# A change to a kernel

A Trainium2 kernel in raw Bass. Each change is traced through the code before it is run; then its result is given, and at the end why.

## The inputs

From the reference program:

~~~python
kernel_name = 'mk_adaln_d2_jaxref_r4_f7faf7'
~~~

The reference program's inputs, by name, type and shape:

~~~text
L0_attn_x: float32 [8, 512, 256]
L0_attn_Wqkv: float32 [768, 256]
L0_attn_Wproj: float32 [256, 256]
L0_attn_bproj: float32 [256]
L0_ffn_centroids: float32 [8, 256]
L0_ffn_ln_g: float32 [8, 256]
L0_ffn_ln_b: float32 [8, 256]
L0_ffn_w1: float32 [8, 1024, 256]
L0_ffn_b1: float32 [8, 1024]
L0_ffn_w2: float32 [8, 256, 1024]
L0_ffn_b2: float32 [8, 256]
L0_c: float32 [8, 256]
L0_wmod: float32 [256, 1536]
L1_attn_Wq: float32 [256, 256]
L1_attn_Wk: float32 [256, 256]
L1_attn_Wv: float32 [256, 256]
L1_attn_Wfc: float32 [256, 256]
L1_ffn_Wg: float32 [256, 8]
L1_ffn_W1: float32 [8, 256, 512]
L1_ffn_W2: float32 [8, 512, 256]
L1_c: float32 [8, 256]
L1_wmod: float32 [256, 1536]
~~~

## The kernel

This version passes the check below. Parts that the changes do not touch are left out, as marked.

~~~python
from contextlib import ExitStack
import numpy as np
import concourse.bass as bass
from concourse import mybir
ALU = mybir.AluOpType
ACT = mybir.ActivationFunctionType
AX = mybir.AxisListType
F32 = mybir.dt.float32
I32 = mybir.dt.int32
U32 = mybir.dt.uint32
P = 128
B, S, D = 8, 512, 256
T = B * S
NT = T // P
TB = S // P
C = D // P
H, HD = 16, 16
E = 8
F0, F1 = 1024, 512
NTILE = NT + E - 1
CAP = T // E
LN_EPS = 1e-5
ATT_EPS = 1e-6
PROB_BITS = 30
SA, CA, GA, SB_, CB, GB = range(6)
def constants():
    p = np.arange(P)
    ident = np.eye(P)
    before = (p[:, None] < p[None, :])
    ones = np.ones((P, P))
    blocks = (p[:, None] // HD == p[None, :] // HD)
    iota_e = np.tile(np.arange(E) - E, (P, 1))
    restart = np.tile((np.arange(E * NT) % NT != 0), (P, 1))
    tile_no = np.tile(np.arange(NTILE + 1), (P, 1))
    return np.concatenate([ident, before, ones, blocks, iota_e, restart, tile_no], 1).astype(np.float32)
def other_token():
    own = (np.arange(P)[:, None] // 16 % 2 == np.arange(32)[None, :] // 16)
    return np.where(own, 0.0, -1e30).astype(np.float32)
N_CONST = 4 * P + E + E * NT + NTILE + 1
def two_layer_kernel(nc, a, dbg=None):
    ctx = ExitStack()
    with ctx:
        def sbuf(name, cols, dt=F32):
            return ctx.enter_context(nc.sbuf_tensor(name, [P, cols], dt))
        def sem(name):
            return ctx.enter_context(nc.semaphore(name))
        x = sbuf("x", NT * D)
        rows = sbuf("rows", NT * D)
        wlo = sbuf("wlo", 16384)
        whi = sbuf("whi", 16384)
        cst = sbuf("cst", N_CONST)
        vs = sbuf("vs", TB * C * (P + 1))
        key = sbuf("key", NT * E)
        slot_i = sbuf("slot_i", NT, I32)
        weight = sbuf("weight", NT)
        modT = sbuf("modT", 2 * 12 * B)
        tile_expert = sbuf("tile_expert", NTILE + 1, I32)
        st = sbuf("st", TB * 6)
        mv = sbuf("mv", TB * 2)
        rstd = sbuf("rstd", TB)
        small = sbuf("small", 64)
        eps_t = sbuf("eps_t", 1)
        idx = [sbuf(f"idx{i}", 1, I32) for i in range(2)]
        psall = ctx.enter_context(nc.psum_tensor("psall", [P, 8 * 512], F32))
        ps = [psall[:, i * 512:(i + 1) * 512] for i in range(8)]
        x3 = x[:, :].rearrange("p (t d) -> p t d", d=D)
        rows3 = rows[:, :].rearrange("p (t d) -> p t d", d=D)
        key3 = key[:, :].rearrange("p (t e) -> p t e", e=E)
        modT4 = modT[:, :].rearrange("p (l j b) -> p l j b", l=2, b=B)
        vs4 = vs[:, :].rearrange("p (k c n) -> p k c n", k=TB, c=C)
        ident, before, ones, blocks = (cst[:, i * P:(i + 1) * P] for i in range(4))
        iota_e = cst[:, 4 * P:4 * P + E]
        restart = cst[:, 4 * P + E:4 * P + E + E * NT]
        tile_no = cst[:, N_CONST - NTILE - 1:N_CONST]
        mean_of = mv[:, :].rearrange("p (k s) -> p k s", s=2)[:, :, 0]
        var_of = mv[:, :].rearrange("p (k s) -> p k s", s=2)[:, :, 1]
        class Carve:
            def __init__(self, region):
                self.region, self.at = region, 0
            def __call__(self, cols, dt=F32):
                ap = self.region[:, self.at:self.at + cols]
                self.at += cols
                assert self.at <= self.region.shape[1], self.at
                return ap if dt is F32 else ap.bitcast(dt)
        mod_d = nc.dram_tensor("mod_rows", [B, 2 * 6 * D], F32).ap()
        slots_in = nc.dram_tensor("slots_in", [NTILE * P, D], F32).ap()
        slots_out = nc.dram_tensor("slots_out", [NTILE * P, D], F32).ap()
        s_x, s_cst, s_w1, s_w2, s_wa, s_modbc = (sem(n) for n in ("s_x", "s_cst", "s_w1", "s_w2", "s_wa", "s_modbc"))
        s_zero, s_scat, s_l1w, s_bias = (sem(n) for n in ("s_zero", "s_scat", "s_l1w", "s_bias"))
        class Chain:
            def __init__(self, eng, name):
                self.eng, self.sem, self.base, self.n, self.off = eng, sem(name), 0, 0, 0
            def put(self, ins):
                ins.then_inc(self.sem, 1)
                self.n += 1
                return ins
            def sync(self):
                self.eng.wait_ge(self.sem, self.off + (self.base + self.n))
            def do(self, ins):
                self.put(ins)
                self.sync()
            def loop(self, i, per):
                self.base, self.n, self.off, self.per = self.base + self.n, 0, i * per, per
            def end(self, times):
                assert self.n == self.per, f"marks in the body: {self.n}, not {self.per}"
                self.base, self.n, self.off = self.base + self.n * times, 0, 0
        def settle(eng):
            eng.nop(nofuse=True)
        def bc_mid(ap, n):
            return ap.unsqueeze(1).broadcast_to([ap.shape[0], n, ap.shape[1]])
        def bc_last(ap, n):
            return ap.unsqueeze(2).broadcast_to([ap.shape[0], ap.shape[1], n])
# ... lines 113 to 122 left out
        with nc.Block() as block:
# ... lines 124 to 141 left out
            def _(eng):
# ... lines 143 to 149 left out
                eng.tensor_tensor(cT, cT, sgm, ALU.mult).then_inc(s_sc, 1)
# ... lines 151 to 160 left out
                for part in (GA, GB):
                    g = mr3[0:B, :, part, :]
                    ch.put(eng.tensor_scalar(gs3, g, 0.0, 2.0, ALU.is_ge, ALU.mult))
                    ch.do(eng.scalar_tensor_tensor(ga3, g, -1.0, g, ALU.mult, ALU.max))
                    ch.do(eng.tensor_scalar(ga3, ga3, 0.25, None, ALU.max))
                    ch.do(eng.scalar_tensor_tensor(g, gs3, -1.0, ga3, ALU.add, ALU.mult))
                eng.memset(small[:, 0:1], 0.0).then_inc(s_mr, 1)
# ... lines 168 to 191 left out
        def normalize(eng, ch, outs, ins):
            ch.do(eng.reciprocal(rstd[:, :], rstd[:, :]))
            for k, (o, i) in enumerate(zip(outs, ins)):
                last = eng.tensor_scalar(o, i, mv[:, 2 * k:2 * k + 1], rstd[:, k:k + 1], ALU.subtract, ALU.mult)
# ... lines 196 to 204 left out
        hT = cv(C * S).rearrange("p (c n) -> p c n", c=C)
# ... lines 206 to 211 left out
        oT = fk.rearrange("p (c n) -> p c n", c=C)
        rr = vs[:, 0:0]
        tg = nb3
        kvm = [key[:, 0:0]] * 2
        extra = sbuf("extra", 4 * P)
# ... lines 217 to 223 left out
        names = ("mv std n nT hT q kv eq ek phiq phik kvo kvm att oT pr xa mv2 std2 h hTT hT2 aff affc gp mv3 std3 n2")
        ev = {n: sem("a_" + n) for n in names.split()}
        with nc.Block() as block:
# ... lines 227 to 236 left out
            def _(eng):
# ... lines 238 to 242 left out
                with eng.Fori(0, B) as b:
                    ch.loop(b, 30)
                    xt = [x3[:, bass.ds(b * TB + k, 1), :].rearrange("p o d -> p (o d)") for k in range(TB)]
                    nbk = [nb3[:, k, :] for k in range(TB)]
                    stats(eng, ch, xt).then_inc(ev["mv"], 1)
                    eng.wait_ge(ev["std"], b + 1)
                    normalize(eng, ch, nbk, xt).then_inc(ev["n"], 1)
# ... lines 250 to 260 left out
                    for c in range(C):
                        eng.tensor_tensor(kvm[c], ps[2 + c][:, 0:P], blocks, ALU.mult)
                        last = eng.tensor_scalar(ksm[c], blocks, ps[2 + c][:, P:P + 1], None, ALU.mult)
# ... lines 264 to 269 left out
                    for c in range(C):
                        last = eng.tensor_tensor(oT[:, c, :], ps[c][:, :], nb[:, c * S:(c + 1) * S], ALU.mult)
                    last.then_inc(ev["oT"], 1)
                    eng.wait_ge(ev["oT"], b + 1)
                    eng.wait_ge(ev["pr"], b + 1)
# ... lines 275 to 278 left out
                    def mb(j):
                        return modbc[:, bass.ds(b, 1), j, :].broadcast_to([P, TB, D])
                    xb = x3[:, bass.ds(b * TB, TB), :]
                    ch.do(eng.tensor_tensor(nb3, nb3, mb(0), ALU.mult))
                    ch.do(eng.tensor_tensor(xb, xb, nb3, ALU.add))
                    stats(eng, ch, xt).then_inc(ev["mv2"], 1)
                    eng.wait_ge(ev["std2"], b + 1)
                    ch.put(normalize(eng, ch, nbk, xt))
                    ch.sync()
                    ch.do(eng.tensor_tensor(nb3, nb3, mb(1), ALU.mult))
                    eng.tensor_tensor(nb3, nb3, mb(2), ALU.add).then_inc(ev["h"], 1)
# ... lines 290 to 299 left out
                    ch.do(eng.tensor_tensor(nb3, nb3, mb(3), ALU.mult))
# ... lines 301 to 304 left out
            def _(eng):
                with eng.Fori(0, B) as b:
# ... lines 307 to 310 left out
                    eng.wait_ge(ev["nT"], b + 1)
                    settle(eng)
                    for c in range(C):
                        last = eng.activation(hT[:, c, :], ps[c][:, :], ACT.Identity, scale=mT(CA, c), bias=mT(SA, c))
                    last.then_inc(ev["hT"], 1)
# ... lines 316 to 323 left out
                    eng.wait_ge(ev["mv2"], b + 1)
# ... lines 325 to 328 left out
                    for c in range(C):
                        last = eng.activation(hT[:, c, :], ps[c][:, :], ACT.Copy)
                    last.then_inc(ev["hT2"], 1)
            @block.tensor
            def _(eng):
                eng.wait_ge(s_cst, 16)
                eng.wait_ge(s_wa, 64)
                with eng.Fori(0, B) as b:
# ... lines 337 to 340 left out
                    last.then_inc(ev["nT"], 1)
                    eng.wait_ge(ev["hT"], b + 1)
                    for j in range(C):
                        for c in range(C):
                            last = eng.matmul(ps[2 + j][:, :], wqkv[:, c, j * P:(j + 1) * P], hT[:, c, :], start=c == 0, stop=c == C - 1)
                    last.then_inc(ev["q"], 1)
                    for k in range(TB):
                        for c in range(C):
                            last = eng.matmul(ps[4 + k][:, :], hT[:, c, k * P:(k + 1) * P], wqkv[:, c, D:3 * D], start=c == 0, stop=c == C - 1)
# ... lines 350 to 361 left out
                    eng.wait_ge(ev["oT"], b + 1)
                    for k in range(TB):
                        for c in range(C):
                            last = eng.matmul(ps[6 + k // 2][:, (k % 2) * D:(k % 2 + 1) * D], oT[:, c, k * P:(k + 1) * P], wproj[:, c, :],
                                              start=c == 0, stop=c == C - 1)
                    last.then_inc(ev["pr"], 1)
# ... lines 368 to 373 left out
                    for k in range(TB):
                        for c in range(C):
                            last = eng.matmul(ps[2][:, k * E:(k + 1) * E], hT[:, c, k * P:(k + 1) * P], cent[:, c, :], start=c == 0, stop=c == C - 1)
# ... lines 377 to 393 left out
        def prefix_dve(eng, ch):
            ch.do(eng.tensor_copy(tt.rearrange("p (e t) -> p e t", e=E), ps[1][:, 0:NT * E].rearrange("p (t e) -> p e t", e=E)))
            ch.do(eng.tensor_tensor_scan(incl, restart, tt, 0.0, ALU.mult, ALU.add))
            ch.do(eng.tensor_tensor(tt, incl, tt, ALU.subtract))
            ch.do(eng.tensor_tensor(te(rank), te(ps[0][:, 0:NT * E]), et_as_te(tt), ALU.add))
        def choose(eng, ch):
            ch.do(eng.tensor_reduce(mx, key3, AX.X, ALU.max))
            ch.do(eng.tensor_tensor(te(eqx), key3, bc_last(mx, E), ALU.is_ge))
            ch.do(eng.tensor_tensor(te(eqx), te(eqx), bc_mid(iota_e, NT), ALU.mult))
            ch.do(eng.tensor_reduce(amin, te(eqx), AX.X, ALU.min))
            return eng.tensor_tensor(te(onehot), bc_mid(iota_e, NT), bc_last(amin, E), ALU.is_equal)
        def place(eng, ch):
# ... lines 406 to 410 left out
            ch.do(eng.tensor_tensor_scan(tiles_incl, ones[:, 0:E], tiles_f, 0.0, ALU.mult, ALU.add))
            ch.do(eng.tensor_tensor(tiles_f, tiles_incl, tiles_f, ALU.subtract))
            ch.do(eng.tensor_scalar(tiles_f, tiles_f, float(P), None, ALU.mult))
            ch.do(eng.tensor_tensor(te(rank), te(rank), bc_mid(tiles_f, NT), ALU.add))
            ch.do(eng.tensor_tensor(rank, rank, onehot, ALU.mult))
# ... lines 416 to 427 left out
        with nc.Block() as block:
            @block.vector
            def _(eng):
# ... lines 431 to 434 left out
                eng.memset(small[:, 0:1], 0.0).then_inc(p_plan, 1)
# ... lines 436 to 450 left out
        class Tile:
            def __init__(self, i, at):
                self.j, self.par, self.pairs = i * 2 + at, at % 2, i + at // 2
# ... lines 454 to 456 left out
        def pipeline(eng, stages, head, count=NTILE):
            def step(i, at):
                for lag, stage in stages:
                    if not isinstance(i, int) or 0 <= at - lag < count:
                        stage(Tile(i, at - lag))
            for at in range(head):
                step(0, at)
# ... lines 464 to 467 left out
            for at in range(head + 2 * pairs, count + max(lag for lag, _ in stages)):
                step(0, at)
        def expert_stage(tag, cv, w_up, w_down, nf, prep_in, hidden_act, finish, waits):
# ... lines 471 to 485 left out
            with nc.Block() as block:
                @block.sync
                def _(eng):
                    waits(eng, "sync")
                    def load(t):
                        if t.after(2):
                            eng.wait_ge(e_["tin"], t.j - 1)
                        eng.dma_start(xin[t.par], in_d[bass.ds(t.j, 1)].rearrange("o p d -> p (o d)")).then_inc(s_in[t.par], 16)
                    pipeline(eng, [(0, load)], head)
                @block.gpsimd
                def _(eng):
                    def store(t):
                        eng.wait_ge(e_["out"], t.j + 1)
                        eng.dma_start(out_d[bass.ds(t.j, 1)].rearrange("o p d -> p (o d)"), fout[t.par]).then_inc(s_st[t.par], 16)
                    pipeline(eng, [(3, store)], head)
                    for par in range(2):
                        eng.wait_ge(s_st[par], 16 * ((NTILE + 1 - par) // 2))
                @block.tensor
                def _(eng):
                    waits(eng, "tensor")
                    def turn_in(t):
                        eng.wait_ge(s_in[t.par], (t.pairs + 1) * 16)
                        if t.after(1):
                            eng.wait_ge(e_["inT"], t.j)
                        for c in range(C):
                            last = eng.transpose(b_in[:, c * P:(c + 1) * P], xin[t.par][:, c * P:(c + 1) * P], ident)
                        last.then_inc(e_["tin"], 1)
                    def up(t):
# ... lines 514 to 517 left out
                        for n in range(nbank):
                            for c in range(C):
                                last = eng.matmul(b_up[n][:, :], inT[t.par][:, c * P:(c + 1) * P],
# ... lines 521 to 523 left out
                    def turn(t):
# ... lines 525 to 527 left out
                        for f in range(nf):
                            last = eng.transpose(b_tr[f // 4][:, (f % 4) * P:(f % 4 + 1) * P], hid[t.par][:, f * P:(f + 1) * P], ident)
                        last.then_inc(e_["tr"], 1)
                    def down(t):
# ... lines 532 to 535 left out
                        for f in range(nf):
                            last = eng.matmul(b_dn[t.par][:, 0:D], hidT[t.par][:, f * P:(f + 1) * P],
# ... lines 538 to 542 left out
                def _(eng):
                    waits(eng, "scalar")
                    def act_in(t):
# ... lines 546 to 550 left out
                        prep_in(eng, e, inT[t.par], b_in).then_inc(e_["inT"], 1)
                    def act_hidden(t):
# ... lines 553 to 557 left out
                        hidden_act(eng, e, hidT[t.par], b_tr).then_inc(e_["act"], 1)
                    pipeline(eng, [(0, act_in), (2, act_hidden)], head)
                @block.vector
                def _(eng):
                    waits(eng, "vector")
                    def copy_hidden(t):
# ... lines 564 to 566 left out
                        for n in range(nbank):
                            last = eng.tensor_copy(hid[t.par][:, n * 512:(n + 1) * 512], b_up[n][:, :])
                        last.then_inc(e_["hid"], 1)
                    def out_rows(t):
                        e = expert_of(eng, t)
                        eng.wait_ge(e_["dn"], t.j + 1)
                        if t.after(2):
                            eng.wait_ge(s_st[t.par], t.pairs * 16)
                        finish(eng, e, fout[t.par], b_dn[t.par]).then_inc(e_["out"], 1)
                    pipeline(eng, [(1, copy_hidden), (3, out_rows)], head)
        cv = Carve(rows)
        g0T = cv(C * E).rearrange("p (c e) -> p c e", c=C)
        be0T = cv(C * E).rearrange("p (c e) -> p c e", c=C)
        b1T = cv(F0 // P * E).rearrange("p (f e) -> p f e", e=E)
        b2bc = cv(E * D).rearrange("p (e d) -> p e d", e=E)
        def waits0(eng, who):
            if who == "sync":
                eng.dma_start(whi[:, :], a["w2"]).then_inc(s_w2, 16)
                eng.dma_start(g0T, a["ln_gT"]).then_inc(s_bias, 16)
                eng.dma_start(be0T, a["ln_bT"]).then_inc(s_bias, 16)
                eng.dma_start(b1T, a["b1T"]).then_inc(s_bias, 16)
                eng.dma_start(b2bc, a["b2"].unsqueeze(0).broadcast_to([P, E, D])).then_inc(s_bias, 16)
            else:
                eng.wait_ge(s_bias, 64)
                if who == "tensor":
                    eng.wait_ge(s_w1, 16)
                    eng.wait_ge(s_w2, 16)
        def prep0(eng, e, dst, bank):
            for c in range(C):
                last = eng.activation(dst[:, c * P:(c + 1) * P], bank[:, c * P:(c + 1) * P], ACT.Identity,
                                      scale=g0T[:, c, bass.ds(e, 1)], bias=be0T[:, c, bass.ds(e, 1)])
            return last
        def relu0(eng, e, dst, banks):
            for f in range(F0 // P):
                last = eng.activation(dst[:, f * P:(f + 1) * P], banks[f // 4][:, (f % 4) * P:(f % 4 + 1) * P], ACT.Relu,
                                      bias=b1T[:, f, bass.ds(e, 1)])
            return last
        def finish0(eng, e, dst, bank):
            return eng.tensor_tensor(dst, bank[:, 0:D], b2bc[:, bass.ds(e, 1), :].rearrange("p o d -> p (o d)"), ALU.add)
        expert_stage("f0", cv, wlo[:, :].rearrange("p (e c n) -> p e c n", e=E, c=C),
                     whi[:, :].rearrange("p (e f n) -> p e f n", e=E, n=D), F0 // P, prep0, relu0, finish0, waits0)
        GR = P // 8
        cv = Carve(whi)
        modbc = cv(B * 4 * D).rearrange("p (b j d) -> p b j d", b=B, d=D)
        wqkv1 = cv(C * 3 * D).rearrange("p (c n) -> p c n", c=C)
        wfc = cv(C * D).rearrange("p (c n) -> p c n", c=C)
        wg = cv(C * E).rearrange("p (c e) -> p c e", c=C)
        mask = cv(32)
        ebd = [cv(GR * P).rearrange("p (g n) -> p g n", g=GR) for _ in range(2)]
        hTk, oTk, n1 = cv(D), cv(D), cv(D)
        qkT = cv(4 * P)
        cw = Carve(wlo)
        qk16 = [cw(4 * 8 * P).rearrange("p (n t) -> p n t", n=4 * 8) for _ in range(2)]
        qg = [cw(H * P).rearrange("p (t h) -> p t h", t=P) for _ in range(2)]
        h1s, h1T, tmp1, tmp2 = cw(D), cw(D), cw(D), cw(D)
        vp = [cw(GR * (HD + 1)).rearrange("p (g n) -> p g n", g=GR) for _ in range(2)]
        sc = [cw(GR * 32).rearrange("p (g n) -> p g n", n=32) for _ in range(2)]
        fin = [vs[:, 0:D], vs[:, D:2 * D]]
        vrow, orow = vs[:, 2 * D:3 * D], vs[:, 3 * D:4 * D]
        oc = extra[:, 0:D].rearrange("p (g d) -> p g d", g=GR)
        ln1, ln2 = ((small[:, o:o + 6], small[:, o + 6:o + 8], small[:, o + 8:o + 9]) for o in (0, 16))
        mx1, rs1 = small[:, 32:48], small[:, 48:64]
        b_s = psall[:, 0:4 * 512].rearrange("p (g n) -> p g n", g=GR)
        b_qk, b_turn, b_o, b_v = ps[4], ps[5], ps[6], ps[7]
        b_pv = b_o[:, 0:GR * (HD + 1)].rearrange("p (g n) -> p g n", g=GR)
        b_lg = b_o[:, 480:480 + E]
        b_pr = b_v[:, D:2 * D]
        qk_d = [nc.dram_tensor(f"qk_turn{i}", [4 * P, P], F32).ap() for i in range(2)]
        v_d = nc.dram_tensor("v_turn", [NT, P, D], F32).ap()
        o_d = [nc.dram_tensor(f"o_turn{i}", [P, D], F32).ap() for i in range(2)]
        class Token:
            def __init__(self, i, at):
                self.t, self.par, self.pairs, self.b = i * 4 + at, at % 2, i * 2 + at // 2, i + at // 4
                self.static = isinstance(i, int)
            def after(self, n):
                return not self.static or self.t >= n
            def wait(self, eng, s, ahead):
                if self.after(-ahead):
                    count = self.t + (ahead + 1)
                    eng.wait_ge(s, min(count, NT) if self.static else count)
        def token_pipeline(eng, stages):
            head = 12
            def step(i, at):
                for lags, stage in stages:
                    tokens = [Token(i, at - lag) if not isinstance(i, int) or 0 <= at - lag < NT else None for lag in lags]
                    if any(tokens):
                        stage(*tokens)
            stages = [(lags if isinstance(lags, tuple) else (lags,), stage) for lags, stage in stages]
            for at in range(head):
                step(0, at)
            with eng.Fori(0, (NT - head) // 4) as i:
                for k in range(4):
# ... lines 659 to 665 stand in the diff
        s_vone, s_ebz = sem("s_vone"), sem("s_ebz")
        with nc.Block() as block:
            @block.sync
            def _(eng):
                eng.dma_start(wqkv1, a["wqkv1"]).then_inc(s_wa, 16)
                eng.dma_start(wfc, a["wfc"]).then_inc(s_wa, 16)
# ... lines 672 to 682 stand in the diff
                    eng.dma_start(qk16[t.par][0:HD], qk_d[t.par].rearrange("(n d) t -> d n t", d=HD)).then_inc(s_qld, 16)
                def load_v(t):
                    if t.after(2):
                        eng.wait_ge(c_["pv"], t.t - 1)
                    else:
                        eng.wait_ge(s_vone, 1)
# ... lines 689 to 702 stand in the diff
                eng.memset(vp[1][:, :, HD:HD + 1], 1.0).then_inc(s_vone, 1)
                eng.memset(ebd[0], 0.0)
                eng.memset(ebd[1], 0.0).then_inc(s_ebz, 1)
                eng.wait_ge(s_wa, 128)
                def gather(t):
                    if t.after(2):
                        eng.wait_ge(c_["f"], t.t - 1)
                    eng.tensor_copy(idx[t.par][:, :], slot_i[:, bass.ds(t.t, 1)]).then_inc(c_["gi"], 1)
                    eng.wait_ge(c_["gi"], t.t + 1)
                    settle(eng)
                    eng.indirect_dma_start(fin[t.par], None, slots_out, bass.IndirectOffsetOnAxis(idx[t.par][:, :].bitcast(U32), 0),
                                           bounds_check=NTILE * P - 1, oob_is_err=False).then_inc(s_gat[t.par], 16)
                def mask_scores(t):
                    eng.wait_ge(c_["comp"], t.t + 1)
                    s3 = sc[t.par]
                    eng.tensor_tensor(s3, s3, bc_mid(mask, GR), ALU.add).then_inc(c_["msk"], 1)
                token_pipeline(eng, [(5, mask_scores), (0, gather)])
            @block.vector
            def _(eng):
                ch = {}
                eng.wait_ge(s_modbc, 128)
                s_d = {n: sem("cd_" + n) for n in "t1 x1 b1 t2 x2 b2 n2a n2b mx rc".split()}
                def then(t, name, ins):
                    ins.then_inc(s_d[name], 1)
                    eng.wait_ge(s_d[name], t.t + 1)
                def xt(t):
                    return x3[:, bass.ds(t.t, 1), :].rearrange("p o d -> p (o d)")
                def mb(t, j):
                    return modbc[:, bass.ds(t.b, 1), j, :].rearrange("p o d -> p (o d)")
                def moments(t, ln, names, done):
                    settle(eng)
                    then(t, names, eng.bn_stats(ln[0], xt(t)))
                    settle(eng)
                    eng.bn_aggr(ln[1], ln[0]).then_inc(c_[done], 1)
                def add_experts(t):
                    eng.wait_ge(s_gat[t.par], t.pairs * 16 + 16)
                    then(t, "t1", eng.scalar_tensor_tensor(tmp1, fin[t.par], weight[:, bass.ds(t.t, 1)], mb(t, 0), ALU.mult, ALU.mult))
                    eng.tensor_tensor(xt(t), xt(t), tmp1, ALU.add).then_inc(c_["f"], 1)
                    eng.wait_ge(c_["f"], t.t + 1)
# ... lines 742 to 748 stand in the diff
                    eng.wait_ge(c_["rs1"], t.t + 1)
                    if t.after(1):
                        eng.wait_ge(c_["nT"], t.t)
                    eng.tensor_scalar(n1, xt(t), ln1[1][:, 0:1], ln1[2], ALU.subtract, ALU.mult).then_inc(c_["n"], 1)
                def norm2(t):
                    eng.wait_ge(c_["rs2"], t.t + 1)
                    if t.after(1):
                        eng.wait_ge(c_["h1r"], t.t)
                        eng.wait_ge(c_["tH"], t.t)
                    then(t, "n2a", eng.tensor_scalar(h1s, xt(t), ln2[1][:, 0:1], ln2[2], ALU.subtract, ALU.mult))
                    then(t, "n2b", eng.tensor_tensor(h1s, h1s, mb(t, 2), ALU.mult))
                    eng.tensor_tensor(h1s, h1s, mb(t, 3), ALU.add).then_inc(c_["h"], 1)
                def keep_logits(t):
                    eng.wait_ge(c_["lg"], t.t + 1)
                    settle(eng)
                    eng.tensor_copy(key3[:, bass.ds(t.t, 1), :].rearrange("p o e -> p (o e)"), b_lg).then_inc(c_["key"], 1)
                def sub_max(t):
                    s3 = sc[t.par]
                    eng.wait_ge(c_["msk"], t.t + 1)
                    then(t, "mx", eng.tensor_reduce(mx1, s3, AX.X, ALU.max))
                    eng.tensor_tensor(s3, s3, bc_last(mx1, 32), ALU.subtract).then_inc(c_["sub"], 1)
                def turn_exp(t):
                    eng.wait_ge(c_["ex"], t.t + 1)
                    if t.after(2):
                        eng.wait_ge(c_["pv"], t.t - 1)
                    else:
                        eng.wait_ge(s_ebz, 1)
                    for q in range(4):
                        rows_q = slice(32 * q, 32 * q + 32)
                        last = eng.transpose(ebd[t.par][rows_q, :, 32 * q:32 * q + 32], sc[t.par][rows_q])
                    last.then_inc(c_["et"], 1)
                def divide(t):
                    eng.wait_ge(c_["pv"], t.t + 1)
                    if t.after(1):
# ... lines 783 to 789 stand in the diff
                s_l = [sem("ca_l1"), sem("ca_l2")]
                eng.preload_act_table_set("natural_log_exp_and_others")
                def rstd_of(t, n, ln, mv_name, done):
                    eng.wait_ge(c_[mv_name], t.t + 1)
                    eng.activation(ln[2], ln[1][:, 1:2], ACT.Ln, bias=eps_t[:, :]).then_inc(s_l[n], 1)
                    eng.wait_ge(s_l[n], t.t + 1)
                    eng.activation(ln[2], ln[2], ACT.Exp, scale=-0.5).then_inc(c_[done], 1)
                def rstd1(t):
                    rstd_of(t, 0, ln1, "mv1", "rs1")
                def rstd2(t):
                    rstd_of(t, 1, ln2, "mv2", "rs2")
                def shift_h(t):
                    eng.wait_ge(c_["nT"], t.t + 1)
                    if t.after(1):
                        eng.wait_ge(c_["qkv"], t.t)
                    settle(eng)
                    for c in range(C):
                        last = eng.activation(hTk[:, c * P:(c + 1) * P], b_turn[:, c * P:(c + 1) * P], ACT.Identity,
                                              scale=modT4[:, 1, 2 * CA + c, bass.ds(t.b, 1)], bias=modT4[:, 1, 2 * SA + c, bass.ds(t.b, 1)])
                    last.then_inc(c_["hT"], 1)
                def copy_oT(t):
                    eng.wait_ge(c_["tO"], t.t + 1)
                    if t.after(1):
                        eng.wait_ge(c_["pr"], t.t)
                    eng.activation(oTk, b_turn[:, D:2 * D], ACT.Copy).then_inc(c_["oT"], 1)
                def compact(t):
                    eng.wait_ge(c_["ss"], t.t + 1)
                    t.wait(eng, c_["et"], -2)
                    for q in range(4):
                        rows_q = slice(32 * q, 32 * q + 32)
                        last = eng.activation(sc[t.par][rows_q], b_s[rows_q, :, 32 * q:32 * q + 32], ACT.Copy)
                    last.then_inc(c_["comp"], 1)
                def order_q(t):
                    eng.wait_ge(s_qld, t.t * 16 + 16)
                    t.wait(eng, c_["ss"], -2)
                    eng.activation(qg[t.par][0:HD], qk16[t.par][0:HD, 0:H, :].rearrange("p h t -> p t h"), ACT.Copy).then_inc(c_["qo"], 1)
                def keep_qkv(t):
                    eng.wait_ge(c_["qkv"], t.t + 1)
                    if t.after(1):
                        eng.wait_ge(s_qst, t.t * 32)
                    eng.activation(qkT, b_qk[:, :], ACT.Copy)
                    eng.activation(vrow, b_v[:, 0:D], ACT.Copy).then_inc(c_["qke"], 1)
                def keep_h(t):
                    eng.wait_ge(c_["h"], t.t + 1)
                    settle(eng)
                    eng.activation(rows3[:, bass.ds(t.t, 1), :].rearrange("p o d -> p (o d)"), h1s, ACT.Copy).then_inc(c_["h1r"], 1)
                    eng.wait_ge(c_["tH"], t.t + 1)
                    if t.after(1):
                        eng.wait_ge(c_["lg"], t.t)
                    eng.activation(h1T, b_turn[:, 0:D], ACT.Copy).then_inc(c_["h1T"], 1)
                def exps(t):
                    eng.wait_ge(c_["sub"], t.t + 1)
                    eng.activation(sc[t.par], sc[t.par], ACT.Exp, scale=HD ** -0.5).then_inc(c_["ex"], 1)
                token_pipeline(eng, [(5, compact), (2, shift_h), (11, keep_h), (2, keep_qkv), (9, copy_oT), (3, order_q),
                                     (1, rstd1), (10, rstd2), (5, exps)])
            @block.tensor
            def _(eng):
                eng.wait_ge(s_wa, 128)
                def scores(t):
                    eng.wait_ge(c_["qo"], t.t + 1)
                    t.wait(eng, c_["comp"], -1)
                    return lambda g: eng.matmul(b_s[:, g, :], qg[t.par][0:HD, 8 * g:8 * g + 8, :].rearrange("p t h -> p (t h)"),
                                                qk16[t.par][0:HD, H:2 * H, 8 * g:8 * g + 8].rearrange("p h t -> p t h"),
                                                start=True, stop=True)
                def weigh(t):
                    eng.wait_ge(c_["et"], t.t + 1)
                    eng.wait_ge(s_vld, t.t * 16 + 16)
                    t.wait(eng, c_["oc"], -1)
                    t.wait(eng, c_["key"], -4)
                    return lambda g: eng.matmul(b_pv[:, g, :], ebd[t.par][:, g, :], vp[t.par][:, g, :], start=True, stop=True)
                def scores_and_weigh(ts, tw):
                    works = [(start(t), done) for start, t, done in ((weigh, tw, "pv"), (scores, ts, "ss")) if t]
                    for g in range(GR):
                        for work, done in works:
                            last = work(g)
                            if g == GR - 1:
                                last.then_inc(c_[done], 1)
                def turn_n(t):
                    eng.wait_ge(c_["n"], t.t + 1)
                    t.wait(eng, c_["oT"], -8)
                    for c in range(C):
                        last = eng.transpose(b_turn[:, c * P:(c + 1) * P], n1[:, c * P:(c + 1) * P], ident)
                    last.then_inc(c_["nT"], 1)
                def turn_o(t):
                    eng.wait_ge(s_old, t.t * 16 + 16)
                    t.wait(eng, c_["h1T"], -2)
                    for c in range(C):
                        last = eng.transpose(b_turn[:, D + c * P:D + (c + 1) * P], orow[:, c * P:(c + 1) * P], ident)
                    last.then_inc(c_["tO"], 1)
                def qkv(t):
# ... lines 880 to 886 stand in the diff
                    for c in range(C):
                        last = eng.matmul(b_v[:, 0:D], hTk[:, c * P:(c + 1) * P], wqkv1[:, c, 2 * D:3 * D], start=c == 0, stop=c == C - 1)
                    last.then_inc(c_["qkv"], 1)
                def turn_h(t):
                    eng.wait_ge(c_["h"], t.t + 1)
                    t.wait(eng, c_["hT"], 9)
                    t.wait(eng, c_["oT"], 1)
                    t.wait(eng, c_["h1T"], -1)
                    for c in range(C):
                        last = eng.transpose(b_turn[:, c * P:(c + 1) * P], h1s[:, c * P:(c + 1) * P], ident)
# ... lines 897 to 903 stand in the diff
                    last.then_inc(c_["pr"], 1)
                def logits(t):
                    eng.wait_ge(c_["h1T"], t.t + 1)
                    t.wait(eng, c_["key"], -1)
                    t.wait(eng, c_["oc"], 3)
                    for c in range(C):
                        last = eng.matmul(b_lg, h1T[:, c * P:(c + 1) * P], wg[:, c, :], start=c == 0, stop=c == C - 1)
                    last.then_inc(c_["lg"], 1)
                token_pipeline(eng, [(2, turn_n), (10, project), (11, turn_h), (2, qkv), (9, turn_o), (11, logits), ((4, 7), scores_and_weigh)])
        q_sub, q_exp, q_part, q_cnt, q_gt, q_ng, q_eq, q_pe, q_one, q_pre, q_plan = (
            sem("q_" + n) for n in "sub exp part cnt gt ng eq pe one pre plan".split())
        thr_f, cand_f = thr.bitcast(F32), cand.bitcast(F32)
        with nc.Block() as block:
            @block.sync
            def _(eng):
                eng.dma_start(wlo[:, 0:8192], a["W1"]).then_inc(s_l1w, 16)
                eng.dma_start(wlo[:, 8192:16384], a["W2"]).then_inc(s_l1w, 16)
            @block.vector
            def _(eng):
                ch = Chain(eng, "s_vq")
                ch.do(eng.tensor_reduce(mx, key3, AX.X, ALU.max))
                eng.tensor_tensor(key3, key3, bc_last(mx, E), ALU.subtract).then_inc(q_sub, 1)
                eng.wait_ge(q_exp, 1)
                ch.do(eng.tensor_reduce(mx, key3, AX.X, ALU.add))
                ch.do(eng.reciprocal(mx, mx))
                ch.do(eng.tensor_tensor(key3, key3, bc_last(mx, E), ALU.mult))
                ch.put(eng.memset(thr, 0))
                ch.put(eng.memset(bit, 1 << (PROB_BITS - 1)))
                ch.sync()
                with eng.Fori(0, PROB_BITS) as i:
                    ch.loop(i, 5)
                    ch.do(eng.tensor_tensor(cand, thr, bit, ALU.bitwise_or))
                    ch.do(eng.tensor_tensor(te(tmp), key3, bc_mid(cand_f, NT), ALU.is_ge))
                    eng.tensor_reduce(part, te(tmp).rearrange("p t e -> p e t"), AX.X, ALU.add).then_inc(q_part, 1)
                    eng.wait_ge(q_cnt, i + 1)
                    ch.do(eng.scalar_tensor_tensor(add_i, ps[0][:, 0:E], float(CAP), bit, ALU.is_ge, ALU.mult))
                    ch.put(eng.tensor_tensor(thr, thr, add_i, ALU.bitwise_or))
                    ch.put(eng.tensor_scalar(bit, bit, 1, None, ALU.logical_shift_right))
                    ch.sync()
                    ch.end(PROB_BITS)
                ch.do(eng.tensor_tensor(te(gtx), key3, bc_mid(thr_f, NT), ALU.is_gt))
                eng.tensor_reduce(part, te(gtx).rearrange("p t e -> p e t"), AX.X, ALU.add).then_inc(q_gt, 1)
                eng.tensor_tensor(te(sel), key3, bc_mid(thr_f, NT), ALU.is_equal).then_inc(q_eq, 1)
                eng.wait_ge(q_pe, 1)
                ch.do(eng.tensor_scalar(ngt, ps[2][:, 0:E], -1.0, float(CAP), ALU.mult, ALU.add))
                prefix_dve(eng, ch)
                ch.do(eng.tensor_tensor(te(rank), te(rank), bc_mid(ngt, NT), ALU.is_lt))
                eng.wait_ge(q_eq, 1)
                ch.do(eng.tensor_tensor(sel, sel, rank, ALU.mult))
                ch.do(eng.tensor_tensor(sel, sel, gtx, ALU.add))
                ch.do(eng.tensor_reduce(anyt, te(sel), AX.X, ALU.max))
                ch.do(eng.tensor_tensor(tmp, key[:, :], sel, ALU.mult))
                ch.do(eng.scalar_tensor_tensor(tmp, sel, -1.0, tmp, ALU.add, ALU.add))
                ch.do(eng.tensor_tensor(te(tmp), te(tmp), bc_last(anyt, E), ALU.mult))
                ch.do(eng.tensor_scalar(anyt, anyt, -1.0, 1.0, ALU.mult, ALU.add))
                ch.do(eng.tensor_tensor(key3, key3, bc_last(anyt, E), ALU.mult))
                ch.do(eng.tensor_tensor(key[:, :], key[:, :], tmp, ALU.add))
# ... lines 961 to 964 left out
                eng.memset(small[:, 0:1], 0.0).then_inc(q_plan, 1)
            @block.scalar
            def _(eng):
                eng.wait_ge(q_sub, 1)
                eng.activation(key[:, :], key[:, :], ACT.Exp).then_inc(q_exp, 1)
# ... lines 970 to 998 left out
        z_gb, z_gi, z_f, z_out = (sem("z_" + n) for n in "gb gi f out".split())
        z_gat = [sem(f"z_gat{k}") for k in range(TB)]
        with nc.Block() as block:
# ... lines 1002 to 1022 left out
            def _(eng):
                ch = Chain(eng, "s_vz")
                eng.memset(small[:, 0:1], 0.0).then_inc(z_f, 1)
                eng.wait_ge(z_gb, 16)
                with eng.Fori(0, B) as b:
                    ch.loop(b, TB)
                    for k in range(TB):
                        xk = x3[:, bass.ds(b * TB + k, 1), :].rearrange("p o d -> p (o d)")
                        eng.wait_ge(z_gat[k], b * 16 + 16)
                        ch.do(eng.scalar_tensor_tensor(fr[k], fr[k], weight[:, bass.ds(b * TB + k, 1)],
                                                       gb1[:, bass.ds(b, 1), :].rearrange("p o d -> p (o d)"), ALU.mult, ALU.mult))
                        eng.tensor_tensor(xk, xk, fr[k], ALU.add).then_inc(z_f, 1)
                    ch.end(B)
def kernel(L0_attn_x, L0_attn_Wqkv, L0_attn_Wproj, L0_attn_bproj, L0_ffn_centroids, L0_ffn_ln_g, L0_ffn_ln_b,
# ... lines 1037 to 1046 left out
    arrays = {
# ... lines 1048 to 1057 left out
        "b2": np.asarray(L0_ffn_b2),
# ... lines 1059 to 1078 left out
~~~

## The check

Each version is built for the chip and then run in the instruction-level simulator with its race detector on. The run must end, and the outputs must be finite and agree with the reference within bounds. A version can fail by a data race, a semaphore race, a deadlock, NaN or inf, wrong values, a read of memory that it has not written, or a refusal by the build. The simulator fills memory that was never written with NaN and refuses most reads of bytes that still belong to an earlier tile.

## Change 1, to the kernel above

~~~diff
--- before.py
+++ after.py
@@ -659,7 +659,7 @@
                     step(i, head + k)
             for at in range(NT, NT + max(max(lags) for lags, _ in stages)):
                 step(0, at)
-        names = "f mv1 rs1 n nT hT qkv qke qo ss comp msk sub ex et pv oc tO oT pr mv2 rs2 h h1r tH h1T lg key gi"
+        names = "f mv1 rs1 n nT hT qkv qke qo ss comp msk sub ex et pv oc tO oT pr pa mv2 rs2 h h1r tH h1T lg key gi"
         c_ = {n: sem("c_" + n) for n in names.split()}
         s_gat = [sem(f"s_gat{i}") for i in range(2)]
         s_qst, s_qld, s_vld, s_ost, s_old = (sem(n) for n in ("s_qst", "s_qld", "s_vld", "s_ost", "s_old"))
@@ -672,11 +672,12 @@
                 eng.dma_start(wg, a["wg"]).then_inc(s_wa, 16)
                 eng.dma_start(mask, a["mask"]).then_inc(s_wa, 16)
                 load_modbc(eng, [(0, GB), (1, GA), (1, CB), (1, SB_)])
-                def turn_qkv(t):
+                def store_qkv(t):
                     eng.wait_ge(c_["qke"], t.t + 1)
                     eng.dma_start(qk_d[t.par].rearrange("(c p) t -> p c t", p=P), qkT.rearrange("p (c t) -> p c t", c=4)).then_inc(s_qst, 16)
                     settle(eng)
                     eng.dma_start(v_d[bass.ds(t.t, 1)].rearrange("o p d -> (o p) d"), vrow).then_inc(s_qst, 16)
+                def load_qk(t):
                     eng.wait_ge(s_qst, t.t * 32 + 32)
                     settle(eng)
                     t.wait(eng, c_["ss"], -2)
@@ -689,14 +690,15 @@
                     settle(eng)
                     eng.dma_start(vp[t.par][:, :, 0:HD], v_d[bass.ds(t.t, 1)].rearrange("o (g t) (h d) -> (o t h) g d", g=GR, d=HD)
                                   ).then_inc(s_vld, 16)
-                def turn_o(t):
+                def store_o(t):
                     eng.wait_ge(c_["oc"], t.t + 1)
                     eng.dma_start(o_d[t.par].rearrange("(g t) (h d) -> (t h) g d", g=GR, d=HD), oc).then_inc(s_ost, 16)
+                def load_o(t):
                     eng.wait_ge(s_ost, t.t * 16 + 16)
                     if t.after(1):
                         eng.wait_ge(c_["tO"], t.t)
                     eng.dma_start(orow, o_d[t.par]).then_inc(s_old, 16)
-                token_pipeline(eng, [(2, turn_qkv), (6, load_v), (8, turn_o)])
+                token_pipeline(eng, [(8, store_o), (8, load_o), (6, load_v), (2, store_qkv), (2, load_qk)])
             @block.gpsimd
             def _(eng):
                 eng.memset(vp[0][:, :, HD:HD + 1], 1.0)
@@ -742,7 +744,8 @@
                     moments(t, ln1, "b1", "mv1")
                 def add_attention(t):
                     eng.wait_ge(c_["pr"], t.t + 1)
-                    then(t, "t2", eng.tensor_tensor(tmp2, b_pr, mb(t, 1), ALU.mult))
+                    eng.tensor_tensor(tmp2, b_pr, mb(t, 1), ALU.mult).then_inc(c_["pa"], 1)
+                    eng.wait_ge(c_["pa"], t.t + 1)
                     then(t, "x2", eng.tensor_tensor(xt(t), xt(t), tmp2, ALU.add))
                     moments(t, ln2, "b2", "mv2")
                 def norm1(t):
@@ -783,7 +786,7 @@
                         eng.wait_ge(s_ost, t.t * 16)
                     then(t, "rc", eng.reciprocal(rs1, b_pv[:, :, HD]))
                     eng.tensor_tensor(oc, b_pv[:, :, 0:HD], bc_last(rs1, HD), ALU.mult).then_inc(c_["oc"], 1)
-                token_pipeline(eng, [(2, norm1), (11, norm2), (8, divide), (10, add_attention), (6, turn_exp), (5, sub_max),
+                token_pipeline(eng, [(2, norm1), (8, divide), (10, add_attention), (11, norm2), (6, turn_exp), (5, sub_max),
                                      (1, add_experts), (11, keep_logits)])
             @block.scalar
             def _(eng):
@@ -880,7 +883,7 @@
                     eng.wait_ge(c_["hT"], t.t + 1)
                     if t.after(1):
                         eng.wait_ge(c_["qke"], t.t)
-                    t.wait(eng, c_["mv2"], -8)
+                    t.wait(eng, c_["pa"], -8)
                     for m in range(4):
                         for c in range(C):
                             eng.matmul(b_qk[:, m * P:(m + 1) * P], wqkv1[:, c, m * P:(m + 1) * P], hTk[:, c * P:(c + 1) * P], start=c == 0, stop=c == C - 1)
@@ -897,7 +900,7 @@
                     last.then_inc(c_["tH"], 1)
                 def project(t):
                     eng.wait_ge(c_["oT"], t.t + 1)
-                    t.wait(eng, c_["mv2"], -1)
+                    t.wait(eng, c_["pa"], -1)
                     t.wait(eng, c_["qke"], 7)
                     for c in range(C):
                         last = eng.matmul(b_pr, oTk[:, c * P:(c + 1) * P], wfc[:, c, :], start=c == 0, stop=c == C - 1)
~~~

### Trace

1. The hunks, in order.
 - `names` gains `pa`, so one more semaphore, `c_["pa"]`, exists.
 - On sync, `turn_qkv` is cut into `store_qkv` and `load_qk`. These touch qk_d, v_d, qkT, vrow, qk16, `s_qst` and `s_qld`.
 - `turn_o` on sync is cut into `store_o` and `load_o` (o_d, oc, orow, `s_ost`, `s_old`, `tO`). The stage list becomes (8, 8, 6, 2, 2).
 - `add_attention`: the tmp2 product increments `pa` in place of `s_d["t2"]`, and a wait on `pa` follows.
 - The vector stage list moves `norm2` from before `divide` to after `add_attention` (ln2 = small[:, 16:25], h1s).
 - `qkv` and `project` on tensor wait on `pa` in place of `mv2` (bank ps[7]).

2. The name `pa`. Each token increments it once, in `eng.tensor_tensor(tmp2, b_pr, mb(t, 1), ALU.mult).then_inc(c_["pa"], 1)`, so after token t it is t+1. The wait is `t.t + 1`. The only incrementer is vector. `t2` stays in `s_d` unused, which is harmless.

3. `qkv` and `project` against b_pr. Does a wait on `pa` cover the read of ps[7]? In a step `at = a`, `project(a-10)` waits for `pa >= a-10`, that is `add_attention(a-11)`, and `qkv(a-2)` waits for `pa >= a-9`, that is `add_attention(a-10)`. The `pa` increment sits on the very instruction that reads b_pr, and nothing later in `add_attention` reads PSUM. Bank 7 is free when it fires, so the bank stays covered.

4. The sync order. In step a it runs store_o(a-8), load_o(a-8), load_v(a-6), store_qkv(a-2), load_qk(a-2).
 - store_o(a-8) waits for `oc` of divide(a-8), which needs weigh(a-8) from tensor step a-1.
 - load_o(a-8) waits for `tO >= a-8`, from turn_o(a-9) in tensor step a. That needs load_o(a-9), from sync step a-1, and `h1T >= a-10`, from keep_h(a-11) in scalar step a.
 - None of these needs store_qkv(a-2): order_q in scalar step a handles a-3, and keep_qkv(a-2) needs `s_qst >= (a-2)*32`, from sync step a-1.
 - load_qk(a-2) waits for `ss >= a-3`, from scores(a-4) in tensor step a, which needs order_q(a-4). No cycle appears.

5. DRAM hazards of the split. load_qk(t) still begins with `eng.wait_ge(s_qst, t.t * 32 + 32)`. The next stores start only after keep_qkv(t+1), which waited for `s_qst >= (t+1)*32`, so two tokens cannot mix in that count. qk_d[par] is rewritten by store_qkv(t) after `qke(t)`; earlier on scalar order_q(t-2) waited for `s_qld`, so the older load has landed. For o_d, load_o(t-1) waited for `tO >= t-1`, and turn_o(t-2) waited for `s_old`. The part of load_v between the printed pieces is left out, but load_qk of an earlier step has already waited for that token's `s_qst` on the same queue.

6. Deadlock on vector from the new order. Step a runs norm1(a-2), divide(a-8), add_attention(a-10), norm2(a-11), then the rest. add_attention(a-10) needs project(a-10), the second stage of tensor step a, behind only turn_n(a-2). turn_n needs `n` from norm1(a-2), which comes first on vector. project needs `oT` of a-10, from scalar step a-1, `pa` of a-11 and `qke >= a-2`, from keep_qkv(a-3) in scalar step a-1. turn_h(a-11), which needs norm2's `h`, stands after project. No cycle.

7. ln2 is a single buffer: `ln1, ln2 = ((small[:, o:o + 6], small[:, o + 6:o + 8], small[:, o + 8:o + 9]) for o in (0, 16))`. What does norm2 see in small[:, 22:24] (mean, var) after the move? First trip, at = 11: add_attention(1) runs `moments(t, ln2, "b2", "mv2")`, whose bn_aggr writes ln2[1] with token 1's mean and variance. Then norm2(0) reads `ln2[1][:, 0:1]`. It takes token 1's mean for token 0. At a middle step, at = 20, token 9 takes token 10's mean. Only the last token, 31, at at = 42, has no successor and is right. The old order ran norm2(a-11) first.

8. Does the rstd operand fail too? rstd2(a-10) rewrites ln2[2] on scalar in step a, but keep_h(a-11) stands earlier in that step with `eng.wait_ge(c_["h"], t.t + 1)`, and `h` is norm2's last instruction. So ln2[2] still holds the right token's value and that read is ordered.

9. The other reader of ln2[1] is scalar: `eng.activation(ln[2], ln[1][:, 1:2], ACT.Ln, bias=eps_t[:, :])` in rstd2. Is bn_aggr of token 1 ordered after that read for token 0? In the old order norm2(0) waited for `rs2 >= 1` before add_attention(1). Now that wait comes after the write. Other paths must be sought. rstd2(0) is in scalar step 10, after rstd1(9) and before exps(5).
 - norm1(9) in vector step 11 waits for `rs1 >= 10`, from rstd1(9), which precedes rstd2(0) on scalar and so proves nothing about it.
 - divide(3) waits for `pv >= 4`, from weigh(3), and the visible waits reach only earlier scalar work.
 - add_attention(1) waits for `pr >= 2`. project(1) waits for `oT >= 2` (copy_oT(1), scalar step 10, before rstd2(0)), `pa >= 1`, and `qke >= 9` (keep_qkv(8), step 10, earlier too).
 - turn_n(9), ahead of project, needs `n` and `oT >= 2`.
 - The first vector wait on scalar work after rstd2(0) is norm2(0)'s own `rs2`, then turn_exp(5)'s wait for `ex >= 6`. Both follow add_attention(1).
 So the Ln read of small[:, 23] on scalar and the bn_aggr write of small[:, 22:24] on vector have no order. The Trainium skill's architecture page says the engines run in parallel and meet only through semaphores, and calls unsynchronised access to one memory a hazard.

10. The line after `divide(t)`'s `if t.after(1)` shows in the diff's context as a wait for `s_ost >= t.t*16`, the store of token 2. That reaches divide(2) and sync, not rstd2(0).

11. Weighing. Two faults come from the one moved stage: the mean of the following token in norm2, certain on every schedule, giving finite wrong h1s, rows and logits; and the unordered pair Ln read against bn_aggr write, which is missing its order on every schedule as well, and recurs from step 11 on. The race detector meets the pair during the run at step 11, while the wrong values are compared only after the run. The forecast is a data race on small[:, 22:24]; wrong values would show if the detector took no notice of that pair.

Verdict before the run: it fails with a data race (chance of passing: 2 in 100).

### Result

The version failed with a data race.

~~~text
RaceCondition: Single-core race (core 0)
WRITE(small) without proper synchronization with prior op READ(small) which is Activation instruction #624, but this WRITE is only synchronized with Activation instructions through #623.
Prior Instruction I-4965 : ACT Activation wait:S[c_mv2]>=1 out=[dt.float32@small_set+24:[[64, 128], [1, 1]]] in=[dt.float32@small_set+23:[[64, 128], [1, 1]], dt.float32@eps_t_set:[[1, 128], [1, 1]], 1, 0] func=ActivationFunctionType.Ln  update:S[ca_l2]++1
Current Instruction I-3987 : DVE BNStatsAggregate out=[dt.float32@small_set+22:[[64, 128], [1, 2]]] in=[dt.float32@small_set+16:[[64, 128], [1, 6]]]  update:S[c_mv2]++1
~~~

## Trying a fix

Steps 7 and 9 found it: Activation #624, the `Ln` read at small+23 after `c_mv2>=1`, is token 0's; the `BNStatsAggregate` write at +22 is token 1's. Placing `norm2` before `add_attention`, still after `divide`, restores both the `rs2` wait and the right mean.

~~~diff
--- before.py
+++ after.py
@@ -787,5 +787,5 @@
                     then(t, "rc", eng.reciprocal(rs1, b_pv[:, :, HD]))
                     eng.tensor_tensor(oc, b_pv[:, :, 0:HD], bc_last(rs1, HD), ALU.mult).then_inc(c_["oc"], 1)
-                token_pipeline(eng, [(2, norm1), (8, divide), (10, add_attention), (11, norm2), (6, turn_exp), (5, sub_max),
+                token_pipeline(eng, [(2, norm1), (8, divide), (11, norm2), (10, add_attention), (6, turn_exp), (5, sub_max),
                                      (1, add_experts), (11, keep_logits)])
             @block.scalar
~~~

`norm2(a-11)` now waits for `rs2` and consumes `ln2` before `add_attention(a-10)` overwrites it, so the `Ln` read and the mean are both covered. `divide(a-8)` ahead of it needs only `weigh(a-8)` from tensor step a-1, which needs `norm2(a-12)` at most, so no cycle appears. The remaining risk is the reordered sync queue in steps past 11, which the first failure may have hidden; its `s_ost` and `s_qst` waits make that small. Chance of passing: 89 in 100.

The patched version passed the check.

The run confirms that `norm2` before `add_attention` clears the race and that values are in bounds; the patched version was not run on a chip. It is a cure. It gives up `add_attention` ahead of `norm2`, but `divide` stays ahead. A second `ln2` set is another place to mend. The forecast's "needs only `weigh(a-8)`" is false: `divide(a-8)` also waits for `s_ost`, from `store_o(a-9)`. Nor is `norm2(a-12)` the last vector stage behind `weigh(a-8)`, which also waits for `key` of `keep_logits(a-12)`. Both come from step a-1, so still no cycle follows. The sync split was not tested alone.

## Why change 1 failed

The deciding rule comes from the message and the Trainium skill's architecture page: engines meet only through semaphores, and unsynchronised access to one memory is a real hazard. Before the change, the `rs2` wait in `norm2` stood ahead of the next token's `add_attention` and protected the single `ln2`. A chip would be exposed too: nothing there keeps token 0's variance and mean until they are used.

The trace in hindsight. The forecast of a data race before the run was right. Step 9 decided it.

Step 11 is false in "certain on every schedule", and step 7's "It takes token 1's mean" goes equally too far. No wait for token 1's aggregate stands before `norm2(0)`'s read (its `rs2` wait is for token 0's Exp on scalar), and the Trainium skill's Vector page measured a following op reading a [P,1] scalar stale. The mean may therefore be either token's (not run). In the patched version `norm2(0)` reads before token 1's aggregate is issued, so it lacks this fault.

Step 8 is false in "So ln2[2] still holds the right token's value": the read of `ln2[2]` is ordered, but by step 9 the Ln that feeds it may already have read token 1's variance.

Step 5 is false in "The part of load_v between the printed pieces is left out": the kernel prints it up to `eng.wait_ge(s_vone, 1)`, and the diff goes on with `settle(eng)` and the DMA.

The result settles the detector doubt in step 11.

To carry over. When a pipeline stage is moved after the stage that produces the next token's data, list every single buffer they share and check which wait inside the moved stage was also ordering another engine's read before the overwrite, and whether the moved stage's own reads still come before it.
